# A change to a kernel

A Trainium2 kernel in Tile for eight cores. Each change is traced through the code before it is run; then its result is given, and at the end why.

## The inputs

From the reference program:

~~~python
kernel_name = 'mk_conv_attn_hybrid_d2_conv_nchw128_6d66e5'
~~~

The reference program's inputs, by name, type and shape, before any split over the cores:

~~~text
x: bfloat16 [8, 128, 56, 56]
L0_conv_offset_w: bfloat16 [18, 128, 3, 3]
L0_conv_offset_b: bfloat16 [18]
L0_conv_conv_w: bfloat16 [128, 128, 3, 3]
L1_attn_Wq: bfloat16 [128, 128]
L1_attn_Wk: bfloat16 [128, 128]
L1_attn_Wv: bfloat16 [128, 128]
L1_ffn_gate_w: bfloat16 [64, 128]
L1_ffn_gate_b: bfloat16 [64]
L1_ffn_weight1: bfloat16 [64, 129, 512]
L1_ffn_weight2: bfloat16 [64, 513, 128]
~~~

## The kernel

This version passes the check below. Parts that the changes do not touch are left out, as marked.

~~~python
import contextlib
import ml_dtypes
import numpy as np
import concourse.bass as bass
import concourse.tile as tile
from concourse import mybir
from concourse.libnrt import PhysicalAddress, get_dma_mask_from_physical, logical_to_physical_core_id
from concourse.kernels.custom_comms.mesh import tile_mesh_alltoall_device
F32 = mybir.dt.float32
BF16 = mybir.dt.bfloat16
FP16 = mybir.dt.float16
I32 = mybir.dt.int32
AF = mybir.ActivationFunctionType
ALU = mybir.AluOpType
AX = mybir.AxisListType
GROUPS = [list(range(8))]
H = W = 56
T = H * W
NT = 25
# ... lines 20 to 32 left out
def tok(i):
    return min(128, T - 128 * i)
# ... lines 35 to 40 left out
def const_tables():
# ... lines 42 to 99 left out
    half = np.zeros((128, 3, 128), np.float32)
# ... lines 101 to 121 left out
class Need:
    def __init__(self, eng, t=0.0, toks=(), bank=None, cols=0, rate=1.05, rank=None):
        self.eng, self.t, self.toks, self.bank, self.cols, self.rate, self.rank = eng, t, toks, bank, cols, rate, rank
class Plan:
# ... lines 126 to 128 left out
        self.at, self.eng = 0.0, None
# ... lines 130 to 139 left out
    def use(self, dur):
        self.now[self.eng] = self.at + dur
        return self.at + dur
# ... lines 143 to 160 left out
    def run(self):
        while self.tasks:
# ... lines 163 to 168 left out
            (self.at, _), self.eng, task = best
            self.step(task)
LAT = 0.2
# ... lines 172 to 174 left out
def kernel(tc, ins, outs):
    nc = tc.nc
    out = outs[0]
    tabs = {k: nc.inline_tensor(v, name="tab_" + k) for k, v in const_tables().items()}
    pid = nc.sync.partition_id()
    with contextlib.ExitStack() as st:
        const = st.enter_context(tc.sbuf_pool(name="const", bufs=1))
        keep = st.enter_context(tc.sbuf_pool(name="keep", bufs=1))
        nc.scalar.preload_act_table_set("natural_log_exp_and_others")
        x_sb = keep.tile([128, T], BF16, name="x_sb")
        xin = ins["x"].rearrange("b c h w -> (b c) (h w)")
        for i, eng in enumerate((nc.sync, nc.scalar, nc.sync, nc.scalar)):
            eng.dma_start(out=x_sb[:, 784 * i:784 * (i + 1)], in_=xin[:, 784 * i:784 * (i + 1)])
        def load(name, shape, dt, src, pool=const, eng=None):
            t = pool.tile(shape, dt, name=name)
            (eng or nc.sync).dma_start(out=t[:], in_=src)
            return t
        grp = load("grp", [128, 128], F32, tabs["grp"][:, :])
        ident = load("ident", [128, 128], BF16, tabs["eye"][:, :])
# ... lines 194 to 215 left out
        b2r = load("b2r", [8, 128], BF16, ins["L1_ffn_weight2"][:, 512, :])
        b1r = const.tile([32, 128], BF16, name="b1r")
        for e in range(8):
            nc.sync.dma_start(out=b1r[4 * e:4 * e + 4, :], in_=ins["L1_ffn_weight1"][e, 128, :].rearrange("(k p) -> k p", p=128))
        half = load("half", [128, 3, 128], F32, tabs["half"][:, :, :])
# ... lines 221 to 228 left out
        onesf = const.tile([128, 1], F32, name="onesf")
        nc.vector.memset(onesf[:], 1.0)
        gst = keep.tile([128, 6], F32, name="gst")
        flagv = keep.tile([128, 2], F32, name="flagv")
        badm = keep.tile([128, 8], BF16, name="badm")
        nc.gpsimd.memset(badm[:], 0.0)
        bade = keep.tile([128, 8, 8], BF16, name="bade")
        bads = keep.tile([1, 1], F32, name="bads")
        bad = keep.tile([1, 1], I32, name="bad")
        t1 = keep.tile([128, NT, 128], F32, name="t1")
        that = keep.tile([128, NT, 129], BF16, name="that")
        nc.vector.memset(that[:, :, 128:129], 1.0)
        thatT = keep.tile([128, T], BF16, name="thatT")
        qT = keep.tile([128, T], BF16, name="qT")
# ... lines 243 to 250 stand in the diff
                if relu:
                    nc.scalar.activation(dst, src, AF.Relu)
                else:
                    nc.scalar.copy(dst, src)
            elif relu:
                nc.vector.tensor_scalar(dst, src, 0.0, None, ALU.max)
            else:
                nc.vector.tensor_copy(dst, src)
        def layer_norm(srcs, dsts, times, pool):
            k, m = len(srcs), srcs[0].shape[0]
            bst = pool.tile([128, 4, 6], F32, name="bst")
            bmv = pool.tile([128, 4, 2], F32, name="bmv")
            rs = pool.tile([128, 4], F32, name="rs")
            for i, src in enumerate(srcs):
                yield Need("dve", times[i])
                nc.vector.bn_stats(bst[0:m, i, :], src)
                t = plan.use(0.2)
# ... lines 268 to 270 left out
            t = plan.use(0.1 + 0.075 * k)
            yield Need("act", t + LAT)
            nc.scalar.activation(rs[0:m, 0:k], bmv[0:m, 0:k, 1], AF.Ln, bias=epsc[0:m, :])
            t = plan.use(0.15)
            yield Need("act", t + 0.1)
            nc.scalar.activation(rs[0:m, 0:k], rs[0:m, 0:k], AF.Exp, scale=-0.5)
            t0 = plan.use(0.12) + LAT
            t = t0
            for i in range(k):
                yield Need("dve", t0)
                nc.vector.tensor_scalar(dsts[i], srcs[i], bmv[0:m, i, 0:1], rs[0:m, i:i + 1], ALU.subtract, ALU.mult)
                t = plan.use(0.25)
            return t
        def project(xo_tile, bank, pool, i0, i1, toks, gate, done):
            n_full = sum(tok(i) for i in range(i0, i1))
            p = None
            for i in range(i0, i1):
# ... lines 288 to 290 left out
                m = tok(i)
# ... lines 292 to 294 left out
                nc.tensor.matmul(dst, x_sb[:, 128 * i:128 * i + m], ident[:], start=False, stop=True)
                t = plan.use(0.68)
            pr = tok(i0)
            yield Need("ev", t + LAT, cols=512)
            copy_ev(t1[0:pr, i0:i1, :].rearrange("p i c -> p (i c)"), p[0:pr, 0:128 * (i1 - i0)])
            t = plan.evac(512) + LAT
            bank.give(t)
            t = yield from layer_norm([t1[0:tok(i), i, :] for i in range(i0, i1)], [that[0:tok(i), i, 0:128] for i in range(i0, i1)], [t] * 4, pool)
            yield Need("pe", t + LAT, (), bank)
            pt = bank.take([128, 1024], BF16)
            for i in range(i0, i1):
                m = tok(i)
                nc.tensor.transpose(pt[:, 128 * (i - i0):128 * (i - i0) + m], that[0:m, i, 0:128], ident[0:m, 0:m])
            t = plan.use(0.27)
            sl = slice(128 * i0, 128 * i0 + n_full)
# ... lines 310 to 316 left out
            t = plan.use(0.28)
# ... lines 318 to 322 left out
        def finish(i0, i1, po, t_po, po_bank, wk_p, stq, bank, gate, done):
            nq = sum(tok(i) for i in range(i0, i1))
            yield Need("ev", t_po + LAT, gate, cols=nq)
            osb = wk_p.tile([128, 512], BF16, name="osb")
            copy_ev(osb[:, 0:nq], po[:, 0:nq])
            t_o = plan.evac(nq) + LAT
# ... lines 329 to 332 left out
            for part in (its[0:2], its[2:4]):
                if not part:
                    continue
                m = tok(part[0])
# ... lines 337 to 340 left out
                t = plan.use(0.09 * len(part))
                z0, zn = part[0] - i0, len(part)
                for z, i in enumerate(part):
                    yield Need("dve", t + LAT)
                    if z == 0:
                        nc.vector.reciprocal(rd[0:m, z0:z0 + zn], pm[0:m, 0:129 * zn].rearrange("p (z c) -> p z c", c=129)[:, :, 128])
                        plan.use(0.08)
                        plan.at = plan.now["dve"]
                    nc.vector.scalar_tensor_tensor(t2b[0:m, i, :], pm[0:m, 129 * z:129 * z + 128], rd[0:m, z0 + z:z0 + z + 1], t1[0:m, i, :], ALU.mult, ALU.add)
                    times.append(plan.use(0.26))
                bank.give(times[-1] + LAT)
            t = yield from layer_norm([t2b[0:tok(i), i, :] for i in its], [h2[0:tok(i), i, :] for i in its], times, stq)
            yield Need("pe", t + LAT, (), bank)
            pt = bank.take([128, 1024], BF16)
            for i in its:
                m = tok(i)
                nc.tensor.transpose(pt[:, 128 * (i - i0):128 * (i - i0) + m], h2[0:m, i, :], ident[0:m, 0:m])
            t = plan.use(0.27)
            yield Need("ev", t + LAT, cols=nq, rate=0.56)
            hT = wk_p.tile([128, 512], BF16, name="hT")
            copy_ev(hT[:, 0:nq], pt[:, 0:nq])
            t = plan.evac(nq, 0.56) + LAT
            bank.give(t)
            yield Need("pe", t, (), bank)
            pl = bank.take([128, 512], F32)
            j, c0 = i0 // 4, 128 * (i0 % 4)
            h, g = 64 * (j % 2), j // 2
            nc.tensor.matmul(pl[:, 0:nq], gwT[:], hT[:, 0:nq])
            t = plan.use(nq * PE_COL + 0.02)
            yield Need("act", t + LAT)
            nc.scalar.activation(L[h:h + 64, 512 * g + c0:512 * g + c0 + nq], pl[h:h + 64, 0:nq], AF.Identity, bias=gbf[h:h + 64, :])
            t = plan.evac(nq) + LAT
# ... lines 373 to 380 stand in the diff
            cw2 = cs.enter_context(tc.sbuf_pool(name="cw2", bufs=2))
            xg_p = cs.enter_context(tc.sbuf_pool(name="xg_p", bufs=3))
            xw_p = cs.enter_context(tc.sbuf_pool(name="xw_p", bufs=3))
            ap_ = cs.enter_context(tc.sbuf_pool(name="ap", bufs=PT_BUFS))
            fin = cs.enter_context(tc.sbuf_pool(name="fin", bufs=2))
            st_p = cs.enter_context(tc.sbuf_pool(name="stp", bufs=3))
            st_f = cs.enter_context(tc.sbuf_pool(name="stf", bufs=3))
            ps_s = cs.enter_context(tc.psum_pool(name="ps_s", bufs=7))
            ps_o = cs.enter_context(tc.psum_pool(name="ps_o", bufs=1))
            xpad = cp.tile([128, 3472], BF16, name="xpad")
            xpv = xpad[:, 0:3364].rearrange("c (h w) -> c h w", h=58)
            nc.gpsimd.memset(xpad[:, 0:59], 0.0)
            nc.gpsimd.memset(xpad[:, 3305:3472], 0.0)
            nc.gpsimd.memset(xpad[:, 57:57 + 58 * 56].rearrange("c (h w) -> c h w", w=58)[:, :, 0:2], 0.0)
            F = cp.tile([128, 26, 96], FP16, name="F")
            nc.gpsimd.memset(F[:], 0.0)
            xim = x_sb.rearrange("c (h w) -> c h w", h=56)
            stats = cp.tile([128, 7, 6], F32, name="stats")
            for i in range(7):
                nc.vector.bn_stats(stats[:, i, :], x_sb[:, 448 * i:448 * (i + 1)])
            mv = cp.tile([128, 2], F32, name="mv")
            nc.vector.bn_aggr(mv[:], stats[:])
            ex = cp.tile([128, 2], F32, name="ex")
            nc.vector.scalar_tensor_tensor(ex[:, 1:2], mv[:, 0:1], mv[:, 0:1], mv[:, 1:2], ALU.mult, ALU.add)
# ... lines 405 to 408 left out
            nc.vector.tensor_tensor(gst[:, 2:3], gst[:, 0:1], gst[:, 0:1], ALU.mult)
            nc.vector.tensor_tensor(gst[:, 3:4], gst[:, 1:2], gst[:, 2:3], ALU.subtract)
            nc.scalar.activation(gst[:, 4:5], gst[:, 3:4], AF.Ln, bias=epsc[:])
            nc.scalar.activation(gst[:, 4:5], gst[:, 4:5], AF.Exp, scale=-0.5)
            rstd = gst[:, 4:5]
            nc.vector.scalar_tensor_tensor(gst[:, 5:6], gst[:, 0:1], -1.0, rstd, ALU.mult, ALU.mult)
            po = ps_s.tile([128, 1024], BF16, name="s")
            for n in range(9):
                nc.tensor.transpose(po[:, 18 * n:18 * n + 18], ow[:, :, n], ident[0:18, 0:18])
            wr = cp.tile([128, 9, 18], F32, name="wr")
            nc.vector.tensor_scalar(wr.rearrange("c n o -> c (n o)"), po[:, 0:162], rstd, None, ALU.mult)
            nc.vector.tensor_copy(wsp[:, :, 0:18], wr[:])
            nc.vector.tensor_sub(wsp[:, :, 18:36], wr[:], wsp[:, :, 0:18])
            nc.scalar.copy(xpv[:, 1:29, 1:57], xim[:, 0:28, :])
            nc.scalar.copy(xpv[:, 29:57, 1:57], xim[:, 28:56, :])
            mb = cp.tile([128, 9], F32, name="mb")
            nc.vector.tensor_copy(mb[:], gst[:, 0:1].to_broadcast([128, 9]))
            pb = ps_s.tile([128, 512], F32, name="s")
            nc.tensor.matmul(pb[0:9, 0:162], mb[:], wr.rearrange("c n o -> c (n o)"))
            bt = cp.tile([9, 9, 18], F32, name="bt")
            nc.vector.scalar_tensor_tensor(bt.rearrange("a n o -> a (n o)"), pb[0:9, 0:162], -1.0, bmask.rearrange("a n o -> a (n o)"), ALU.mult, ALU.mult)
            bs = cp.tile([9, 18], F32, name="bs")
            nc.vector.tensor_reduce(bs[:], bt.rearrange("a n o -> a o n"), axis=AX.X, op=ALU.add)
            nc.vector.tensor_copy(bcs[0:9, 0:18], bs[:])
            nc.vector.tensor_sub(bcs[0:9, 18:36], bs[:], bcs[0:9, 0:18])
            S_, O = Bank(ps_s, 7, "s"), Bank(ps_o, 1, "o")
            B = M = S_
            PT = Bank(ap_, PT_BUFS, "pT")
            def evacuate(bank, t, pairs, toks, rate=1.05, relu=False, give=True):
                for dst, src, cols in pairs:
                    yield Need("ev", t + LAT, cols=cols, rate=rate)
                    copy_ev(dst, src, relu)
# ... lines 441 to 461 left out
            def windows(b):
# ... lines 463 to 465 left out
                src = xim[:, 5 * b:5 * b + 11, 0:11]
                src = bass.AP(tensor=src.tensor, offset=src.offset, ap=[src.ap[0], [5, 10], [56, 11], [1, 11]])
# ... lines 468 to 480 left out
            def f32t(name, k):
                return cp.tile([128, 26, k], F32, name=name)
            def f16t(name, k):
                return cp.tile([128, 26, k], FP16, name=name)
            P, R, D_, FR = f32t("P", 18), f32t("R", 18), f32t("Dd", 18), f32t("FR", 18)
            fe, nw1, nw2, pk = f32t("fe", 9), f32t("nw1", 9), f32t("nw2", 9), f32t("pk", 9)
            NAB = f16t("NAB", 18)
# ... lines 488 to 492 left out
            def features(c):
# ... lines 494 to 534 left out
                yield from vop("D", big, lambda: v.tensor_tensor(D_[:, s], P[:, s], R[:, s], ALU.subtract), "R")
                yield from vop("FR", big, lambda: v.scalar_tensor_tensor(FR[:, s], D_[:, s], 0.0, D_[:, s], ALU.is_lt, ALU.add), "D")
                yield from vop("NAB", big, lambda: v.scalar_tensor_tensor(NAB[:, s], D_[:, s], 0.0, R[:, s], ALU.is_lt, ALU.subtract), "D")
                fy, fx, NA, NB = FR[:, s, y], FR[:, s, x], NAB[:, s, y], NAB[:, s, x]
# ... lines 539 to 609 left out
            def sample(b):
# ... lines 611 to 627 left out
                for z, (mms, n0, n1) in enumerate(units):
# ... lines 629 to 631 left out
                    c0 = mms[0][2]
# ... lines 633 to 655 left out
            def attend(x):
                i0, i1 = BLOCKS[x]
                q0, nq = 128 * i0, sum(tok(i) for i in range(i0, i1))
# ... lines 659 to 668 left out
                for a in range(0, i0, per):
                    units.append([(nq * z, i, 0, nq, False) for z, i in enumerate(range(a, min(a + per, i0)))])
                total = sum(len(g) for g in units)
                box = {"cnt": 0, "po": None, "first": units[0]}
                for k, g in enumerate(units):
                    yield Need("pe", 0.0, [quad[q] for q in range((i1 - 1) // 4 + 1)], B)
                    s_ps = B.take([128, 512], F32)
                    for col, i, qo, w, diag in g:
                        m = tok(i)
                        nc.tensor.matmul(s_ps[0:m, col:col + w], thatT[:, 128 * i:128 * i + m], qT[:, q0 + qo:q0 + qo + w])
                    te = plan.use(sum(z[3] * PE_COL for z in g))
                    chain_e.append(Tok())
                    chain_v.append(Tok())
                    plan.spawn(ATT, weigh(x, g, s_ps, te, box, total, len(chain_e) - 1))
            chain_e, chain_v = [Tok(0)], [Tok(0)]
            def weigh(x, g, s_ps, t, box, total, u):
                rows = tok(g[0][1])
# ... lines 686 to 688 left out
                nc.scalar.activation(pT[0:rows, 0:wide], s_ps[0:rows, 0:wide], AF.Exp)
# ... lines 690 to 692 left out
                for col, i, qo, w, diag in g:
                    if diag:
                        yield Need("pool", t)
                        m = tok(i)
                        wd = min(128, w, m)
                        nc.gpsimd.tensor_tensor(pT[0:m, col:col + wd], pT[0:m, col:col + wd], m01[0:m, 0:wd], ALU.mult)
                        t = plan.use(0.3) + LAT
                yield Need("pe", t, [chain_v[u - 1]], O if g is box["first"] else None)
# ... lines 701 to 703 left out
                for col, i, qo, w, diag in g:
                    nc.tensor.matmul(po[:, qo:qo + w], that[0:tok(i), i, 1:129], pT[0:tok(i), col:col + w], start=(box["cnt"] == 0), stop=(box["cnt"] == total - 1))
                    box["cnt"] += 1
                t = plan.use(sum(z[3] * PE_COL for z in g))
                PT.give(t + LAT)
                chain_v[u].hit(0.0)
                if box["cnt"] == total:
                    plan.spawn(FIN, finish(*BLOCKS[x], po, t, O, fin, st_f, S_, [fin_done[x - 2]] if x >= 2 else [], fin_done[x]))
            def setup_late():
                for k in (0, 5):
                    nn = range(k, min(k + 5, 9))
                    yield Need("pe", 0.0, [tokS[0]], S_)
                    pc = S_.take([128, 1024], BF16)
                    for i, n in enumerate(nn):
                        nc.tensor.transpose(pc[:, 128 * i:128 * i + 128], cw[:, :, n], ident[:])
                    t = plan.use(0.34)
                    yield Need("act", t + LAT)
                    nc.scalar.copy(cwT[:, nn[0]:nn[-1] + 1, :].rearrange("c n o -> c (n o)"), pc[:, 0:128 * len(nn)])
# ... lines 722 to 725 left out
                t = plan.use(0.07)
                yield Need("act", t + LAT)
                nc.scalar.activation(amat[:], pa[:, 0:128], AF.Copy, scale=float(128 ** -0.5))
# ... lines 729 to 731 left out
                yield Need("pool", 0.0, [pool0], rank=1.5)
                wvf = cp.tile([128, 1], F32, name="wvf")
                nc.gpsimd.tensor_copy(wvf[:], wv[:, 0:1])
                wvd = cp.tile([128, 128], BF16, name="wvd")
                nc.gpsimd.memset(wvd[:], 0.0)
                nc.gpsimd.tensor_scalar(wvd[:, 0:127], wv[:, 1:128], wvf[:], None, ALU.subtract)
                nc.gpsimd.tensor_copy(gbf[:], gb[:])
                t = plan.use(0.9) + LAT
                yield Need("pe", t, [], S_)
                pv = S_.take([128, 1024], BF16)
                nc.tensor.transpose(pv[:, 0:128], wvd[:], ident[:])
                nc.tensor.transpose(pv[:, 128:192], gw[:], ident[0:64, 0:64])
                t = plan.use(0.14)
                yield Need("act", t + LAT)
                nc.scalar.copy(wvx[:, 0:128], pv[:, 0:128])
                nc.scalar.copy(gwT[:, 0:64], pv[:, 128:192])
                nc.scalar.copy(gwT[:, 64:128], pv[:, 128:192])
# ... lines 749 to 755 stand in the diff
                pa = S_.take([128, 512], F32)
                nc.tensor.matmul(pa[:, 0:128], a8[:], a8[:])
                t = plan.use(0.25)
                a8b = cp.tile([128, 128], F32, name="a8b")
                yield Need("act", t + LAT)
                nc.scalar.copy(a8b[:], pa[:, 0:128])
                t = plan.evac(128) + LAT
                S_.give(t)
                yield Need("pe", t, [], S_)
                pa = S_.take([128, 512], F32)
                nc.tensor.matmul(pa[:, 0:128], a8b[:], a8b[:])
                t = plan.use(0.25)
                yield Need("act", t + LAT)
                nc.scalar.activation(a8[:], pa[:, 0:128], AF.Square, accum_out=flagv[:, 1:2])
# ... lines 770 to 772 left out
            def flag():
                fm = cp.tile([128, 1], F32, name="fm")
                yield Need("dve", 0.0, [*tokO, setup_done[1]])
                nc.vector.tensor_reduce(flagv[:, 0:1], OF[:], axis=AX.XY, op=ALU.max, apply_absolute_value=True)
                nc.vector.tensor_scalar(fm[:], flagv[:, 0:1], OFF_LIM, None, ALU.is_lt)
                t = plan.use(0.65)
                yield Need("pe", t + LAT, [], S_)
                pz = S_.take([128, 512], F32)
                nc.tensor.matmul(pz[0:1, 0:1], fm[:], onesf[:], start=True, stop=True)
                nc.tensor.matmul(pz[0:1, 1:2], flagv[:, 1:2], onesf[:], start=True, stop=True)
                t = plan.use(0.1)
                yield Need("dve", t + LAT)
                fl = cp.tile([1, 3], F32, name="fl")
                nc.vector.tensor_scalar(fl[:, 0:1], pz[0:1, 0:1], 127.5, None, ALU.is_gt)
                nc.vector.tensor_scalar(fl[:, 1:2], pz[0:1, 1:2], 1.0, None, ALU.is_lt)
                nc.vector.tensor_tensor(fl[:, 2:3], fl[:, 0:1], fl[:, 1:2], ALU.mult)
                nc.vector.tensor_scalar(badm[0:1, 0:1], fl[:, 2:3], -1.0, 1.0, ALU.mult, ALU.add)
                S_.give(plan.use(0.35) + LAT)
# ... lines 791 to 797 left out
            with tc.manual_schedule(engines={mybir.EngineType.PE, mybir.EngineType.Activation, mybir.EngineType.DVE, mybir.EngineType.Pool}):
# ... lines 799 to 808 left out
        def slow_conv():
            with contextlib.ExitStack() as cs:
# ... lines 811 to 814 left out
                xo = sp.tile([128, 9, T], BF16, name="xo_s")
                table = dp.tile([3600, 128], BF16, name="table")
                with contextlib.ExitStack() as c2:
# ... lines 818 to 821 left out
                    xn = q1.tile([128, T], BF16, name="xn")
                    nc.vector.tensor_scalar(xn[:], x_sb[:], gst[:, 4:5], gst[:, 5:6], ALU.mult, ALU.add)
                    xr = q1.tile([56, 56, 128], BF16, name="xr")
                    for y in range(56):
                        pt = ps.tile([128, 1024], BF16, name="pt")
                        nc.tensor.transpose(pt[0:56, 0:128], xn[:, 56 * y:56 * y + 56], ident[:])
# ... lines 828 to 831 left out
                with contextlib.ExitStack() as c2:
# ... lines 833 to 835 left out
                    with contextlib.ExitStack() as c3:
# ... lines 837 to 844 left out
                            po = ps.tile([128, 512], F32, name="pc")
# ... lines 846 to 857 left out
                        fy, fx = P[:, :, 0:9], P[:, :, 9:18]
# ... lines 859 to 869 left out
                        nc.vector.tensor_tensor(cw_[:, :, :, 2], fy, ox, ALU.mult)
                    for n in range(9):
                        xt = q1.tile([128, 3328], BF16, name="xt")
                        for t in range(26):
                            acc = sp2.tile([128, 128], F32, name="acc")
                            for k in range(3):
                                gk = sp2.tile([128, 128], BF16, name="gk%d" % k)
                                nc.gpsimd.indirect_dma_start(out=gk[:], out_offset=None, in_=table[:, :], in_offset=bass.IndirectOffsetOnAxis(ap=ci[:, t, n, k:k + 1], axis=0))
                                if k == 0:
                                    nc.vector.tensor_scalar(acc[:], gk[:], cw_[:, t, n, 0:1], None, ALU.mult)
                                else:
                                    nc.vector.scalar_tensor_tensor(acc[:], gk[:], cw_[:, t, n, k:k + 1], acc[:], ALU.mult, ALU.add)
# ... lines 882 to 884 left out
                            nc.tensor.transpose(pt[:, 0:128], ab[:], ident[:])
                            nc.scalar.copy(xt[:, 128 * t:128 * t + 128], pt[:, 0:128])
                        nc.vector.tensor_copy(xo[:, n, :].rearrange("c (h w) -> c h w", w=56), xt[:, 0:3248].rearrange("c (h w) -> c h w", w=58)[:, :, 0:56])
                bank = Bank(ps, 2, "pc")
                for i in range(0, NT, 4):
                    plan.spawn(0, project(lambda i, n: xo[:, 3 * (n % 3) + n // 3, 128 * i:128 * i + tok(i)], bank, sp2, i, min(i + 4, NT), lambda i: [], [], Tok()))
                    plan.run()
        def slow_attention():
            with contextlib.ExitStack() as cs:
# ... lines 894 to 898 left out
                for j in range(7):
                    po = ps_o.tile([128, 512], F32, name="po")
                    for i in range(4 * j, min(4 * j + 4, NT)):
                        m = tok(i)
                        n = 128 * i + m
                        sc = sp.tile([128, T], F32, name="sc")
                        for a in range(0, n, 512):
                            w = min(512, n - a)
                            pz = ps.tile([128, 512], F32, name="pz")
                            nc.tensor.matmul(pz[0:m, 0:w], qT[:, 128 * i:n], thatT[:, a:a + w])
                            nc.vector.tensor_copy(sc[0:m, a:a + w], pz[0:m, 0:w])
                        pz = ps.tile([128, 1024], BF16, name="pz")
                        nc.tensor.transpose(pz[0:m, 0:m], mneg[0:m, 0:m], ident[0:m, 0:m])
                        nc.vector.tensor_tensor(sc[0:m, 128 * i:n], sc[0:m, 128 * i:n], pz[0:m, 0:m], ALU.add)
                        mx = stq.tile([128, 1], F32, name="mx")
                        nc.vector.tensor_reduce(mx[0:m, :], sc[0:m, 0:n], axis=AX.X, op=ALU.max)
                        nc.vector.tensor_scalar(mx[0:m, :], mx[0:m, :], -1.0, None, ALU.mult)
                        pb = sp.tile([128, T], BF16, name="pb")
                        nc.scalar.activation(pb[0:m, 0:n], sc[0:m, 0:n], AF.Exp, bias=mx[0:m, :])
                        for k in range(i + 1):
                            w = tok(k)
                            pz = ps.tile([128, 1024], BF16, name="pz")
                            nc.tensor.transpose(pz[0:w, 0:m], pb[0:m, 128 * k:128 * k + w], ident[0:m, 0:m])
                            pk = sp.tile([128, 128], BF16, name="pk")
                            nc.vector.tensor_copy(pk[0:w, 0:m], pz[0:w, 0:m])
                            nc.tensor.matmul(po[:, 128 * (i - 4 * j):128 * (i - 4 * j) + m], that[0:w, k, 1:129], pk[0:w, 0:m], start=(k == 0), stop=(k == i))
                    plan.spawn(0, finish(4 * j, min(4 * j + 4, NT), po, 0.0, Bank(ps_o, 0, "po"), sp, stq, Bank(ps_m, 2, "m"), [], Tok()))
                    plan.run()
        def experts(exact, stream=None):
            with contextlib.ExitStack() as lt:
                late = lt.enter_context(tc.sbuf_pool(name="late", bufs=1))
                w1 = late.tile([128, 8, 512], BF16, name="w1")
                nc.sync.dma_start(out=w1[:], in_=ins["L1_ffn_weight1"][:, 0:128, :].rearrange("e d h -> d e h"))
                w2 = late.tile([128, 8, 4, 128], BF16, name="w2")
                for e in range(8):
                    nc.sync.dma_start(out=w2[:, e], in_=ins["L1_ffn_weight2"][e, 0:512, :].rearrange("(k p) o -> p k o", p=128))
                D = late.tile([128, 1600], BF16, name="D")
                pooled = late.tile([128, 64], BF16, name="pooled")
                recv1 = late.tile([128, 8, 8], BF16, name="recv1")
                send2 = late.tile([128, 8, 8], BF16, name="send2")
                recv2 = late.tile([128, 8, 8], BF16, name="recv2")
                outT = late.tile([128, T], BF16, name="outT")
                gath = late.tile([128, 8, T], BF16, name="gath")
                with contextlib.ExitStack() as cs:
                    fp = cs.enter_context(tc.sbuf_pool(name="fp", bufs=1))
                    fp2 = cs.enter_context(tc.sbuf_pool(name="fp2", bufs=2))
                    ps_f = cs.enter_context(tc.psum_pool(name="ps_f", bufs=4))
                    ps_1 = cs.enter_context(tc.psum_pool(name="ps_1", bufs=1))
                    ps_2 = cs.enter_context(tc.psum_pool(name="ps_2", bufs=2))
# ... lines 948 to 1060 stand in the diff
            (recv,) = cc.sems
            cc.remote_dma_broadcast_einops(bade[:], badm[:], remote_sem=recv, repeat="R p f -> S p R f")
            cc.wait_inc(recv, 16, acquire=[bade[:]])
        nc.gpsimd.tensor_tensor(bade[0:1, 0:4, 0:2], bade[0:1, 0:4, 0:2], bade[0:1, 4:8, 0:2], ALU.add)
        nc.gpsimd.tensor_tensor(bade[0:1, 0:2, 0:2], bade[0:1, 0:2, 0:2], bade[0:1, 2:4, 0:2], ALU.add)
        nc.gpsimd.tensor_tensor(bade[0:1, 0:1, 0:2], bade[0:1, 0:1, 0:2], bade[0:1, 1:2, 0:2], ALU.add)
        nc.gpsimd.tensor_tensor(bads[:], bade[0:1, 0, 0:1], bade[0:1, 0, 1:2], ALU.add)
        nc.gpsimd.tensor_scalar(bad[:], bads[:], 1.0, None, ALU.min)
        badv = nc.values_load(bad[0:1, 0:1], min_val=0, max_val=1)
        with tc.If(badv != 0, preferred_fallthrough_block=False):
            slow_conv()
            slow_attention()
            experts(True, "again")
CUTS = (0, 512, 1024, 1536, 2048, 2560, T)
def gather_out(tc, nc, out, outT, gath, pid, stream):
    outv = out.rearrange("b c h w -> c b (h w)")
    cuts = list(zip(CUTS[:-1], CUTS[1:]))
    with tc.collective(replica_groups=GROUPS, shared_outs=[gath[:]], sems=len(cuts), stream=stream) as cc:
        for arm in tc.SwitchCoreId([mybir.EngineType.Pool], n=512):
            rank = arm.logical % 8
            root = logical_to_physical_core_id(arm.logical - rank, arm.node_id_4 & 1, trn_type="TRN2")
            if rank == 0:
                cc.wait_entry_barrier(synchronizes=[gath[:]])
                inc = 0
                for r in range(1, 8):
                    ph = logical_to_physical_core_id(arm.logical + r, arm.node_id_4 & 1, trn_type="TRN2")
                    inc += bin(get_dma_mask_from_physical(ph, root)).count("1")
                for sem, (a, b) in zip(cc.sems, cuts):
                    cc.wait_inc(sem, inc, acquire=[gath[:, :, a:b]])
            else:
                mask = get_dma_mask_from_physical(arm.pa.phys, root)
                for sem, (a, b) in zip(cc.sems, cuts):
                    cc.remote_dma(gath[:, rank, a:b], outT[:, a:b], remote_sem=sem, pid=PhysicalAddress.from_phys(root).pnc, routing_id=arm.pa.rid, dma_engine_mask=mask)
    with tc.If(pid == 0):
        for a, b in cuts:
            nc.sync.dma_start(out=outv[:, 0, a:b], in_=outT[:, a:b])
        for a, b in cuts:
            nc.sync.dma_start(out=outv[:, 1:8, a:b], in_=gath[:, 1:8, a:b])
~~~

## The check

Each version is built for the chip and then run in the instruction-level simulator with its race detector on. The run must end, and the outputs must be finite and agree with the reference within bounds. A version can fail by a data race, a semaphore race, a deadlock, NaN or inf, wrong values, a read of memory that it has not written, or a refusal by the build. The simulator fills memory that was never written with NaN and refuses most reads of bytes that still belong to an earlier tile. Tile gives a tile its slot at its first write; tiles of one tag take their slots in the order in which the code first writes them, while other ready work may be reordered; a deadlock over slots is found when the kernel is built. The race detector takes semaphore waits and drains, with what follows from them, as order. Queue order serves between TensorE's matmuls and transposes, except in the row-tile case below; on another engine it does not order a compute instruction's write after an earlier compute instruction's read, whatever the distance. It also counts as data races, when nothing orders them, two engines on one PSUM bank and 32-partition quadrant, reads included; two matmuls from different row tiles of one tiling mode into one bank and quadrant; and two Pool instructions in which different Q7 cores both read or both write the same 16 partitions, the cores being counted from each operand's start partition. A wait on an engine's compute instruction covers its earlier compute instructions. Most reads of SBUF or PSUM bytes last written under another tensor's name are refused, padding included.

## Change 1, to the kernel above

~~~diff
--- before.py
+++ after.py
@@ -243,8 +243,14 @@
         t2b = keep.tile([128, NT, 128], BF16, name="t2b")
         h2 = keep.tile([128, NT, 128], BF16, name="h2")
         L = keep.tile([128, 1600], F32, name="L")
-        cand = keep.tile([128, 4, 8], F32, name="cand")
-        nc.vector.memset(cand[:], -3.0e38)
+        cand = keep.tile([128, 2, 4, 8], F32, name="cand")
+        nc.vector.memset(cand[:], 0.0)
+        nc.vector.memset(cand[64:128, 1, 3, :], -3.0e38)
+        pr = keep.tile([128, 1600], BF16, name="pr")
+        zs = keep.tile([128, 4], F32, name="zs")
+        nc.gpsimd.memset(zs[:], 0.0)
+        nms = keep.tile([128, 4], F32, name="nms")
+        nc.gpsimd.memset(nms[:], 3.0e38)
         plan = Plan()
         def copy_ev(dst, src, relu=False):
             if plan.eng == "act":
@@ -373,8 +379,14 @@
             bank.give(t)
             if i1 % 4 == 0 or i1 == NT:
                 yield Need("dve", t)
-                nc.vector.max(cand[h:h + 64, g, :], L[h:h + 64, 512 * g:512 * g + c0 + nq])
-                t = plan.use(0.6)
+                nc.vector.max(cand[h:h + 64, h // 64, g, :], L[h:h + 64, 512 * g:512 * g + c0 + nq])
+                t = plan.use(0.6) + 0.1
+                yield Need("dve", t)
+                nc.vector.tensor_scalar(nms[h:h + 64, g:g + 1], cand[h:h + 64, h // 64, g, 0:1], -1.0, None, ALU.mult)
+                t = plan.use(0.08) + LAT
+                yield Need("act", t, rank=55.0)
+                nc.scalar.activation(pr[h:h + 64, 512 * g:512 * g + c0 + nq], L[h:h + 64, 512 * g:512 * g + c0 + nq], AF.Exp, bias=nms[h:h + 64, g:g + 1], accum_out=zs[h:h + 64, g:g + 1])
+                plan.use(0.6)
             done.hit(t)
         with contextlib.ExitStack() as cs:
             cp = cs.enter_context(tc.sbuf_pool(name="cp", bufs=1))
@@ -749,7 +761,7 @@
                 nc.gpsimd.tensor_copy(wvx[:, 128:129], ident[:, 127:128])
                 S_.give(plan.evac(300) + LAT)
                 yield Need("pool", t, rank=4.0)
-                a8 = cp.tile([128, 128], F32, name="a8")
+                a8 = wr.rearrange("c n o -> c (n o)")[:, 0:128]
                 nc.gpsimd.tensor_scalar(a8[:], amat[:], 128.0 / SCORE_LIM, None, ALU.mult)
                 t = plan.use(0.5) + LAT
                 yield Need("pe", t, [], S_)
@@ -948,113 +960,151 @@
                     ps_3 = cs.enter_context(tc.psum_pool(name="ps_3", bufs=1))
                     ones64 = fp.tile([64, 128], F32, name="ones64")
                     nc.gpsimd.memset(ones64[:], 1.0)
-                    pc = ps_3.tile([128, 512], F32, name="w")
-                    for h in range(2):
-                        nc.tensor.matmul(pc[:, 32 * h:32 * h + 32], half[:, h, :], cand.rearrange("p g k -> p (g k)"))
-                    ca = fp.tile([128, 4, 2, 8], F32, name="ca")
-                    nc.vector.tensor_copy(ca.rearrange("p g h k -> p h g k"), pc[:, 0:64].rearrange("p (h g k) -> p h g k", h=2, g=4))
-                    caf = ca.rearrange("p g h k -> p (g h k)")
-                    top8 = fp.tile([128, 8], F32, name="top8")
-                    nc.vector.max(top8[:], caf)
-                    nmax = fp.tile([128, 1], F32, name="nmax")
-                    nc.vector.tensor_scalar(nmax[:], top8[:, 0:1], -1.0, None, ALU.mult)
-                    pr = fp.tile([128, 1600], BF16, name="pr")
-                    zs = fp.tile([128, 2], F32, name="zs")
-                    nc.gpsimd.memset(zs[:], 0.0)
-                    nc.scalar.activation(pr[:, 0:1536], L[:, 0:1536], AF.Exp, bias=nmax[:], accum_out=zs[:, 0:1])
-                    nc.scalar.activation(pr[0:64, 1536:1600], L[0:64, 1536:1600], AF.Exp, bias=nmax[0:64, :], accum_out=zs[0:64, 1:2])
-                    if exact:
-                        car = fp.tile([128, 4, 2, 8], F32, name="car")
-                        nc.vector.match_replace(car.rearrange("p g h k -> p (g h k)"), top8[:], caf, -3.0e38)
-                        nc.vector.tensor_scalar(car[:], car[:], -1.0e38, 3.0e38, ALU.is_gt, ALU.mult)
-                        lst = fp.tile([128, 4, 8], F32, name="lst")
+                    cnt = fp.tile([128, 4], F32, name="cnt")
+                    nc.gpsimd.memset(cnt[:], 0.0)
+                    pf = {}
+                    def residual(j, pool):
+                        pf[j] = pool.tile([128, 512], F32, name="pf")
+                        for i in range(4 * j, min(4 * j + 4, NT)):
+                            m = tok(i)
+                            nc.tensor.matmul(pf[j][:, 128 * (i - 4 * j):128 * (i - 4 * j) + m], t2b[0:m, i, :], ident[0:m, 0:m], start=(i == 4 * j), stop=False)
+                    with tc.manual_schedule(engines={mybir.EngineType.PE, mybir.EngineType.Activation, mybir.EngineType.DVE}):
+                        pc = ps_3.tile([128, 512], F32, name="pf")
+                        nc.tensor.matmul(pc[:, 0:64], half[:, 2, :], cand.rearrange("p h g k -> p (h g k)"))
+                        for j in range(4):
+                            residual(j, ps_f)
+                        top8 = fp.tile([128, 8], F32, name="top8")
+                        if exact:
+                            ca = fp.tile([128, 4, 2, 8], F32, name="ca")
+                            nc.vector.tensor_copy(ca.rearrange("p g h k -> p h g k"), pc[:, 0:64].rearrange("p (h g k) -> p h g k", h=2, g=4))
+                            caf = ca.rearrange("p g h k -> p (g h k)")
+                            nc.vector.max(top8[:], caf)
+                            car = fp.tile([128, 4, 2, 8], F32, name="car")
+                            nc.vector.match_replace(car.rearrange("p g h k -> p (g h k)"), top8[:], caf, -3.0e38)
+                            nc.vector.tensor_scalar(car[:], car[:], -1.0e38, 3.0e38, ALU.is_gt, ALU.mult)
+                            lst = fp.tile([128, 4, 8], F32, name="lst")
+                            for h in range(2):
+                                hs = slice(64 * h, 64 * h + 64)
+                                nc.vector.tensor_tensor(lst[hs], car[hs, :, h, :], ca[hs, :, h, :], ALU.add)
+                        else:
+                            nc.vector.max(top8[:], pc[:, 0:64])
+                        nmax = fp.tile([128, 1], F32, name="nmax")
+                        nc.vector.tensor_scalar(nmax[:], top8[:, 0:1], -1.0, None, ALU.mult)
+                        fx = fp.tile([128, 4], F32, name="fx")
+                        nc.scalar.activation(fx[:], nms[:], AF.Exp, bias=nmax[:], scale=-1.0)
+                        dgf = fp.tile([128, 4, 128], BF16, name="dgf")
+                        for g in range(4):
+                            nc.scalar.activation(dgf[:, g, :], ident[:], AF.Copy, scale=fx[:, g:g + 1])
+                        SEG = [(128, 512, 4, 128)] * 3 + [(64, 64, 1, 64)]
+                        dTs = []
+                        pp = ps_1.tile([128, 512], F32, name="pf")
+                        def select(g):
+                            hp, w, nt, m = SEG[g]
+                            gs = slice(512 * g, 512 * g + w)
+                            if exact:
+                                Lr = fp2.tile([128, 512], F32, name="Lr")
+                                nc.vector.match_replace(Lr[0:hp, 0:w], lst[0:hp, g, :], L[0:hp, gs], -3.0e38)
+                                nc.vector.scalar_tensor_tensor(D[0:hp, gs], Lr[0:hp, 0:w], -1.0e38, pr[0:hp, gs], ALU.is_lt, ALU.mult)
+                            else:
+                                nc.vector.scalar_tensor_tensor(D[0:hp, gs], L[0:hp, gs], top8[0:hp, 7:8], pr[0:hp, gs], ALU.is_ge, ALU.mult)
+                        def turn(g):
+                            hp, w, nt, m = SEG[g]
+                            pd = ps_2.tile([128, 512], F32, name="w")
+                            for t in range(nt):
+                                nc.tensor.matmul(pd[0:m, 128 * t:128 * t + hp], D[0:hp, 512 * g + 128 * t:512 * g + 128 * t + m], dgf[0:hp, g, 0:hp])
+                            dT = fp2.tile([128, 4, 128], BF16, name="dT%d" % g)
+                            src = pd[0:m, 0:128 * nt].rearrange("p (t e) -> p t e", e=128)[:, :, 0:hp]
+                            if g == 2:
+                                nc.vector.tensor_copy(dT[0:m, 0:nt, 0:hp], src)
+                            else:
+                                nc.scalar.copy(dT[0:m, 0:nt, 0:hp], src)
+                            dTs.append(dT)
+                        def pool_sum(g):
+                            hp, w, nt, m = SEG[g]
+                            for h in range(hp // 64):
+                                for t in range(nt):
+                                    nc.tensor.matmul(pp[:, 0:64], h2[0:m, 4 * (2 * g + h) + t, :], dTs[g][0:m, t, 64 * h:64 * h + 64], start=(g + h + t == 0), stop=(g == 3))
+                        for g in range(4):
+                            select(g)
+                        zf = fp.tile([128, 4], F32, name="zf")
+                        nc.vector.tensor_tensor(zf[:], zs[:], fx[:], ALU.mult)
+                        turn(0)
+                        turn(1)
+                        pool_sum(0)
+                        pz = ps_3.tile([128, 512], F32, name="pf")
+                        nc.tensor.matmul(pz[:, 0:4], half[:, 2, :], zf[:])
+                        Zs = fp.tile([128, 1], F32, name="Zs")
+                        nc.vector.tensor_reduce(Zs[:], pz[:, 0:4], axis=AX.X, op=ALU.add)
+                        rz = fp.tile([128, 1], F32, name="rz")
+                        nc.vector.reciprocal(rz[:], Zs[:])
+                        dg = fp.tile([128, 64], F32, name="dg")
+                        nc.vector.tensor_scalar(dg[0:64, :], half[0:64, 0, 0:64], rz[0:64, :], None, ALU.mult)
+                        turn(2)
+                        pool_sum(1)
+                        turn(3)
+                        pzb = ps_3.tile([128, 512], F32, name="pf")
+                        nc.tensor.matmul(pzb[:, 0:64], ones64[0:64, :], dg[0:64, :])
+                        rzb = fp.tile([128, 64], F32, name="rzb")
+                        nc.scalar.copy(rzb[:], pzb[:, 0:64])
+                        pool_sum(2)
+                        pool_sum(3)
+                        nc.vector.tensor_tensor(pooled[:], pp[:, 0:64], rzb[:], ALU.mult)
+                    tile_mesh_alltoall_device(tc, recv1[:], pooled.rearrange("p (s f) -> p s f", s=8), replica_groups=GROUPS, stream=stream)
+                    with tc.manual_schedule(engines={mybir.EngineType.PE, mybir.EngineType.Activation, mybir.EngineType.DVE}):
+                        ph = ps_2.tile([128, 32, 8], F32, name="w")
+                        nc.tensor.matmul(ph.rearrange("p a b -> p (a b)"), b1r[:], ident[0:32, 0:32].unsqueeze(2).to_broadcast([32, 32, 8]), start=True, stop=False)
+                        py = ps_2.tile([128, 8, 8], F32, name="w")
+                        nc.tensor.matmul(py.rearrange("p a b -> p (a b)"), b2r[:], ident[0:8, 0:8].unsqueeze(2).to_broadcast([8, 8, 8]), start=True, stop=False)
+                        residual(4, ps_1)
+                        residual(5, ps_3)
+                        rf = fp.tile([128, 4], F32, name="rf")
+                        nc.vector.tensor_scalar(rf[:], fx[:], rz[:], None, ALU.mult)
+                        for g in range(4):
+                            hp, w, nt, m = SEG[g]
+                            nc.vector.tensor_scalar(D[0:hp, 512 * g:512 * g + w], D[0:hp, 512 * g:512 * g + w], rf[0:hp, g:g + 1], None, ALU.mult)
+                        for e in range(8):
+                            for k in range(4):
+                                nc.tensor.matmul(ph[:, 4 * e + k, :], w1[:, e, 128 * k:128 * k + 128], recv1[:, :, e], start=False, stop=(e == 7 and k == 3))
+                        hg = fp.tile([128, 32, 8], BF16, name="hg")
+                        nc.scalar.activation(hg[:], ph[:], AF.Gelu)
+                        if not exact:
+                            junk = fp.tile([128, 512], BF16, name="junk")
+                            for g in range(4):
+                                hp, w, nt, m = SEG[g]
+                                nc.vector.tensor_scalar(junk[0:hp, 0:w], L[0:hp, 512 * g:512 * g + w], top8[0:hp, 7:8], None, ALU.is_ge, ALU.add, accum_out=cnt[0:hp, g:g + 1])
+                            pk = ps_2.tile([128, 512], F32, name="w")
+                            nc.tensor.matmul(pk[:, 0:4], half[:, 2, :], cnt[:])
+                            cs1 = fp.tile([128, 2], F32, name="cs1")
+                            nc.vector.tensor_reduce(cs1[:, 0:1], pk[:, 0:4], axis=AX.X, op=ALU.add)
+                            nc.vector.tensor_scalar(cs1[:, 1:2], cs1[:, 0:1], 8.0, None, ALU.is_equal)
+                        for e in range(8):
+                            for k in range(4):
+                                nc.tensor.matmul(py[:, e, :], w2[:, e, k, :], hg[:, 4 * e + k, :], start=False, stop=(e == 7 and k == 3))
+                        nc.vector.tensor_copy(send2.rearrange("p b e -> p e b"), py[:])
+                    tile_mesh_alltoall_device(tc, recv2[:], send2[:], replica_groups=GROUPS, stream=stream)
+                    with tc.manual_schedule(engines={mybir.EngineType.PE, mybir.EngineType.Activation, mybir.EngineType.DVE}):
+                        if not exact:
+                            pk = ps_2.tile([128, 512], F32, name="w")
+                            nc.tensor.matmul(pk[0:1, 0:1], cs1[:, 1:2], onesf[:])
+                            nc.vector.tensor_scalar(badm[0:1, 1:2], pk[0:1, 0:1], 127.5, None, ALU.is_lt)
+                        pz = ps_2.tile([128, 512], F32, name="w")
                         for h in range(2):
-                            hs = slice(64 * h, 64 * h + 64)
-                            nc.vector.tensor_tensor(lst[hs], car[hs, :, h, :], ca[hs, :, h, :], ALU.add)
-                    pp = ps_1.tile([128, 64], F32, name="pp")
-                    first = True
-                    for g in range(4):
-                        hp, w = (128, 512) if g < 3 else (64, 64)
-                        gs = slice(512 * g, 512 * g + w)
-                        if exact:
-                            Lr = fp2.tile([128, 512], F32, name="Lr")
-                            nc.vector.match_replace(Lr[0:hp, 0:w], lst[0:hp, g, :], L[0:hp, gs], -3.0e38)
-                            nc.vector.scalar_tensor_tensor(D[0:hp, gs], Lr[0:hp, 0:w], -1.0e38, pr[0:hp, gs], ALU.is_lt, ALU.mult)
-                        else:
-                            nc.vector.scalar_tensor_tensor(D[0:hp, gs], L[0:hp, gs], top8[0:hp, 7:8], pr[0:hp, gs], ALU.is_ge, ALU.mult)
-                        pd = ps_2.tile([128, 512], F32, name="w")
-                        m = min(128, w)
-                        nt = w // m
-                        for t in range(nt):
-                            nc.tensor.matmul(pd[0:m, 128 * t:128 * t + hp], D[0:hp, 512 * g + 128 * t:512 * g + 128 * t + m], ident[0:hp, 0:hp])
-                        dT = fp2.tile([128, 4, 128], BF16, name="dT")
-                        nc.scalar.copy(dT[0:m, 0:nt, 0:hp], pd[0:m, 0:128 * nt].rearrange("p (t e) -> p t e", e=128)[:, :, 0:hp])
-                        for h in range(hp // 64):
-                            for t in range(nt):
-                                i = 4 * (2 * g + h) + t
-                                nc.tensor.matmul(pp[:], h2[0:m, i, :], dT[0:m, t, 64 * h:64 * h + 64], start=first, stop=(g == 3))
-                                first = False
-                    pz = ps_3.tile([128, 512], F32, name="w")
-                    nc.tensor.matmul(pz[:, 0:2], half[:, 2, :], zs[:])
-                    Zs = fp.tile([128, 1], F32, name="Zs")
-                    nc.vector.tensor_reduce(Zs[:], pz[:, 0:2], axis=AX.X, op=ALU.add)
-                    rz = fp.tile([128, 1], F32, name="rz")
-                    nc.vector.reciprocal(rz[:], Zs[:])
-                    dg = fp.tile([128, 64], F32, name="dg")
-                    nc.vector.tensor_scalar(dg[0:64, :], half[0:64, 0, 0:64], rz[0:64, :], None, ALU.mult)
-                    pzb = ps_3.tile([128, 512], F32, name="w")
-                    nc.tensor.matmul(pzb[:, 0:64], ones64[0:64, :], dg[0:64, :])
-                    rzb = fp.tile([128, 64], F32, name="rzb")
-                    nc.scalar.copy(rzb[:], pzb[:, 0:64])
-                    nc.vector.tensor_tensor(pooled[:], pp[:], rzb[:], ALU.mult)
-                    tile_mesh_alltoall_device(tc, recv1[:], pooled.rearrange("p (s f) -> p s f", s=8), replica_groups=GROUPS, stream=stream)
-                    ph = ps_2.tile([128, 32, 8], F32, name="w")
-                    nc.tensor.matmul(ph.rearrange("p a b -> p (a b)"), b1r[:], ident[0:32, 0:32].unsqueeze(2).to_broadcast([32, 32, 8]), start=True, stop=False)
-                    for e in range(8):
-                        for k in range(4):
-                            nc.tensor.matmul(ph[:, 4 * e + k, :], w1[:, e, 128 * k:128 * k + 128], recv1[:, :, e], start=False, stop=(e == 7 and k == 3))
-                    hg = fp.tile([128, 32, 8], BF16, name="hg")
-                    nc.scalar.activation(hg[:], ph[:], AF.Gelu)
-                    py = ps_2.tile([128, 8, 8], F32, name="w")
-                    nc.tensor.matmul(py.rearrange("p a b -> p (a b)"), b2r[:], ident[0:8, 0:8].unsqueeze(2).to_broadcast([8, 8, 8]), start=True, stop=False)
-                    for e in range(8):
-                        for k in range(4):
-                            nc.tensor.matmul(py[:, e, :], w2[:, e, k, :], hg[:, 4 * e + k, :], start=False, stop=(e == 7 and k == 3))
-                    nc.vector.tensor_copy(send2.rearrange("p b e -> p e b"), py[:])
-                    tile_mesh_alltoall_device(tc, recv2[:], send2[:], replica_groups=GROUPS, stream=stream)
-                    pz = ps_2.tile([128, 512], F32, name="w")
-                    for h in range(2):
-                        nc.tensor.matmul(pz[64 * h:64 * h + 64, 0:128], recv2.rearrange("p r e -> p (r e)"), ident[:])
-                    oe = fp.tile([128, 128], BF16, name="oe")
-                    nc.vector.tensor_scalar(oe[:], pz[:, 0:128], rz[:], None, ALU.mult)
-                    for j in range(7):
-                        a, b = 4 * j, min(4 * j + 4, NT)
-                        w = min(512, T - 512 * j)
-                        pf = ps_f.tile([128, 512], F32, name="pf")
-                        for i in range(a, b):
-                            m = tok(i)
-                            nc.tensor.matmul(pf[:, 128 * (i - a):128 * (i - a) + m], t2b[0:m, i, :], ident[0:m, 0:m], start=(i == a), stop=False)
-                        hs = slice(64 * (j % 2), 64 * (j % 2) + 64)
-                        nc.tensor.matmul(pf[:, 0:w], oe[hs, :], D[hs, 512 * (j // 2):512 * (j // 2) + w], start=False, stop=True)
-                        if j % 2:
-                            nc.scalar.copy(outT[:, 512 * j:512 * j + w], pf[:, 0:w])
-                        else:
-                            nc.vector.tensor_copy(outT[:, 512 * j:512 * j + w], pf[:, 0:w])
-                    if not exact:
-                        cnt = fp.tile([128, 4], F32, name="cnt")
-                        nc.gpsimd.memset(cnt[:], 0.0)
-                        junk = fp.tile([128, 512], BF16, name="junk")
-                        for g in range(4):
-                            hp, w = (128, 512) if g < 3 else (64, 64)
-                            nc.vector.tensor_scalar(junk[0:hp, 0:w], L[0:hp, 512 * g:512 * g + w], top8[0:hp, 7:8], None, ALU.is_ge, ALU.add, accum_out=cnt[0:hp, g:g + 1])
-                        pk = ps_3.tile([128, 512], F32, name="w")
-                        nc.tensor.matmul(pk[:, 0:4], half[:, 2, :], cnt[:])
-                        cs1 = fp.tile([128, 2], F32, name="cs1")
-                        nc.vector.tensor_reduce(cs1[:, 0:1], pk[:, 0:4], axis=AX.X, op=ALU.add)
-                        nc.vector.tensor_scalar(cs1[:, 1:2], cs1[:, 0:1], 8.0, None, ALU.is_equal)
-                        pk = ps_3.tile([128, 512], F32, name="w")
-                        nc.tensor.matmul(pk[0:1, 0:1], cs1[:, 1:2], onesf[:])
-                        nc.vector.tensor_scalar(badm[0:1, 1:2], pk[0:1, 0:1], 127.5, None, ALU.is_lt)
+                            nc.tensor.matmul(pz[64 * h:64 * h + 64, 0:128], recv2.rearrange("p r e -> p (r e)"), ident[:])
+                        oe = fp.tile([128, 128], BF16, name="oe")
+                        nc.scalar.copy(oe[:], pz[:, 0:128])
+                        for j in range(7):
+                            w = min(512, T - 512 * j)
+                            if j == 6:
+                                residual(6, ps_f)
+                            hs = slice(64 * (j % 2), 64 * (j % 2) + 64)
+                            nc.tensor.matmul(pf[j][:, 0:w], oe[hs, :], D[hs, 512 * (j // 2):512 * (j // 2) + w], start=False, stop=True)
+                            if j == 0:
+                                nc.vector.tensor_copy(outT[:, 0:256], pf[j][:, 0:256])
+                                nc.scalar.copy(outT[:, 256:512], pf[j][:, 256:512])
+                            elif j % 2:
+                                nc.scalar.copy(outT[:, 512 * j:512 * j + w], pf[j][:, 0:w])
+                            else:
+                                nc.vector.tensor_copy(outT[:, 512 * j:512 * j + w], pf[j][:, 0:w])
                     gather_out(tc, nc, out, outT, gath, pid, stream)
         experts(False)
         with tc.collective(replica_groups=GROUPS, shared_outs=[bade[:]], sems=1, stream="flags") as cc:
~~~

### Trace

1. Hunks in diff order.
 - `cand` becomes [128, 2, 4, 8]. `pr` moves to pool `keep`, `zs` grows to [128, 4] there, and `nms` [128, 4] is new.
 - `finish` writes `cand[h:h + 64, h // 64, g, :]`, negates its first column into `nms`, and runs an Exp into `pr` with `accum_out` on `zs`.
 - `a8` becomes a view of `wr`.
 - `experts` is reordered under three `manual_schedule` blocks, with `residual`, `select`, `turn` and `pool_sum`. PSUM tags are `pf` in ps_f, ps_1 and ps_3, and `w` in ps_2. `dgf`, `fx`, `zf`, `rf` and `dT0` to `dT3` are new. `D` is scaled in place, and the evacuation of `pf[0]` is split.

2. `cand`: all zeros, then `cand[64:128, 1, 3, :]` is -3.0e38. For j=0, h=0 and g=0, rows 0:64 of slot 0 are written; for j=1, h=64, rows 64:128 of slot 1; for j=6, h=0 and g=3, slot 0. Does the single matmul with `half[:, 2, :]` still give each row all candidates? The table is in left-out lines, but the old code used the same slice to add `zs` and `cnt` over both halves, so it sums rows p and p±64. Each slot holds zero in the other half, so value plus zero returns the value. Slot 1, g=3 gives -3.0e38, the value for the absent j=7. The 64 columns equal the old 2x32 set.

3. `nms` starts at 3.0e38 and `zs` at 0. For j=0 rows 0:64, column 0 are written; for j=6 rows 0:64, column 3. Rows 64:128 of column 3 keep their initial values. `fx = exp(-nms + nmax)` there is exp of about -3e38. The Trainium skill says exp gives 0 far negative, so `zf` is 0·0 with no NaN. Elsewhere `fx` is exp(local max - global max), at most 1.

4. Who writes `pr` before `select`? For g=0..2 both halves write 512 columns; for g=3 only rows 0:64 and 64 columns are written, and `SEG[3]` reads exactly that. `finish` has no printed assignment to `pr`; `project` has its own local `pr = tok(i0)`, so the closure in `finish` sees the tile. The block end satisfies `c0 + nq` = 512, or 64 for j=6, and the `L` columns come from activations already issued.

5. Do the numbers agree? Old weights are exp(L - top)/Z. The new product is pr·fx = exp(L - gmax)·exp(gmax - top), the same value. `Zs` is the sum of zs·fx over halves and segments. `turn` multiplies by diagonal `dgf`, so `pp` is unnormalised and `rzb` divides by Z. For the output, `D` is scaled by `rf = fx·rz` while `oe` no longer carries rz. The factor is applied once in each direction. Extra bf16 roundings of `dgf` and `D` are small.

6. The in-place scale of `D` follows `turn` reading `D` on TensorE. Could it overwrite early? The write on VectorE depends on those reads, and Tile emits the wait for a write after a read. `rf` also needs `rz`, which comes late. The final matmuls read `D` after the scale through the same tracking.

7. `a8` on `wr`: 162 fp32 per row, so a 128-column slice fits. Readers of `wr` are the two VectorE wsp instructions and the matmul into `pb`, all emitted earlier; the GpSimd write gets its waits. The later reads of `a8` are through the name `wr`, which also holds the newest bytes. SBUF operand, GpSimd legal. Left-out lines could read `wr`, but the printed uses end before it.

8. Space: `keep` gains 3200 for `pr`, 128 for `cand` and two small tiles; `cp` loses 512. The total cannot be formed from the printed lines. In `experts`, four `dT` tags at two buffers take 8192 bytes against 2048, and `pr` has left `fp`; the cp pools are closed by then.

9. PSUM: ps_f 4, ps_1 1, ps_2 2 and ps_3 1 make eight banks with one tag each.
 - ps_3 passes pc, pz, pzb, pf[5]: the reader of pc is `max` (or the copy to `ca`), of pz the reduce, of pzb the ScalarE copy, each before the next first write.
 - ps_1 passes pp and then pf[4], after `pooled`.

10. Does a queue order cycle with ps_2's two slots? Order is pd0, pd1, pd2, pd3, ph, py, pk, pk, pz. TensorE issues turn(2) after pz, needing pd0 read by ScalarE. ScalarE issues fx, dgf, dT0, dT1, dT3, rzb, with nothing ahead of dT0 waiting on turn(2). VectorE issues dT2 after dg, which needs only pz. turn(3) needs pd1 free, read by dT1. In block two, pk needs ph's slot, freed by the Gelu, and ph's matmuls stand before pk; py's matmuls follow. VectorE's junk counts need only `L` and `top8`. In block three pk can take the first pk's slot, freed by the reduce into `cs1`, which its matmul waits for anyway. There is no cycle.

11. ps_f: pf[0..3] fill four slots, and `residual(6, ps_f)` stands after the matmul of j=5. Its slot is freed by both copies of pf[0], which need only the j=0 matmul. It closes.

12. Accumulation: `residual` starts only at i=4j, and later column ranges find clear bits and overwrite, then `oe` adds. Each open group has its own bank, so interleaving pk or `ph` matmuls clears nothing of theirs. `py` is opened by the bias matmul over all 64 columns before pk uses another bank.

13. Split evacuation: `nc.vector.tensor_copy(outT[:, 0:256], ...)` and `nc.scalar.copy(outT[:, 256:512], ...)` read one bank from two engines. The Trainium skill (PSUM page) makes even two reads a collision. Are they ordered? Tile serialises any same-bank pair of two engines within one tensor, and both name `pf[0]`, so the second waits. Manual scheduling fixes order, not the dependencies.

14. Operands: `max` reads PSUM with one tensor input; `scalar_tensor_tensor` inputs all start at partition 0; `tensor_tensor(pooled, pp, rzb)` takes one PSUM input. `AF.Copy` with `scale=fx[:, g:g + 1]` is a per-partition pointer, which the Trainium skill allows an ACTIVATE. `cnt` is zeroed by GpSimd before the counts.

15. Forecast: no fault is established. The riskiest new access is the two-engine read of `pf[0]`, closed by same-bank serialisation; behind it stand the unsummed attention-phase space and the Copy with pointer scale. The version is expected to pass.

Verdict before the run: it passes the check (chance of passing: 77 in 100).

### Result

The version passed the check.

## Why change 1 passed

A near version was refused by the build:

~~~text
ValueError: I-2852: Engine Pool is invalid for TensorScalarPtr instruction. Must be DVE. A scalar_tensor_tensor runs only on the Vector engine (DVE), and the compiler refuses the program. Use nc.vector.scalar_tensor_tensor
~~~

From that version to this one:

~~~diff
--- before.py
+++ after.py
@@ -762,5 +762,5 @@
                 S_.give(plan.evac(300) + LAT)
                 yield Need("pool", t, rank=4.0)
-                a8 = cp.tile([128, 128], F32, name="a8")
+                a8 = wr.rearrange("c n o -> c (n o)")[:, 0:128]
                 nc.gpsimd.tensor_scalar(a8[:], amat[:], 128.0 / SCORE_LIM, None, ALU.mult)
                 t = plan.use(0.5) + LAT
@@ -1007,6 +1007,5 @@
                                 nc.vector.scalar_tensor_tensor(D[0:hp, gs], Lr[0:hp, 0:w], -1.0e38, pr[0:hp, gs], ALU.is_lt, ALU.mult)
                             else:
-                                eng = nc.gpsimd if g == POOL_SEG else nc.vector
-                                eng.scalar_tensor_tensor(D[0:hp, gs], L[0:hp, gs], top8[0:hp, 7:8], pr[0:hp, gs], ALU.is_ge, ALU.mult)
+                                nc.vector.scalar_tensor_tensor(D[0:hp, gs], L[0:hp, gs], top8[0:hp, 7:8], pr[0:hp, gs], ALU.is_ge, ALU.mult)
                         def turn(g):
                             hp, w, nt, m = SEG[g]
@@ -1123,5 +1122,4 @@
             slow_attention()
             experts(True, "again")
-POOL_SEG = 1
 CUTS = (0, 512, 1024, 1536, 2048, 2560, T)
 def gather_out(tc, nc, out, outT, gath, pid, stream):
~~~

The easiest place to break was the selection step, which the change moves into `select`. Its masked product has three tensor or pointer inputs, `L[0:hp, gs]`, `top8[0:hp, 7:8]` and `pr[0:hp, gs]`. The line that keeps it legal is `nc.vector.scalar_tensor_tensor(D[0:hp, gs], L[0:hp, gs], top8[0:hp, 7:8], pr[0:hp, gs], ALU.is_ge, ALU.mult)`.

The near version had `eng = nc.gpsimd if g == POOL_SEG else nc.vector` with `POOL_SEG = 1`, so segment 1 went to Pool. The build answered "Engine Pool is invalid for TensorScalarPtr instruction. Must be DVE". The rule comes from that message: a `scalar_tensor_tensor` runs only on the Vector engine. The Pool instruction that stays, `nc.gpsimd.tensor_scalar(a8[:], amat[:], ...)`, is another operation.

The two versions also differ in `a8`, a tile of its own before and a view of `wr` now. The message does not concern it.

The other real risks close in the code. `pf[0]` is read by two engines, which Tile orders within one bank of one tensor. The unused half of `nms`, column 3, holds 3.0e38, so `fx` is 0 there and `zf` is 0. The in-place scaling of `D` waits for the matmuls of `turn` that read it.

On a chip. No chip run of this version is shown, and a pass in the simulator leaves that open.

The trace in hindsight. The forecast was right. The deciding step for legality is 14, but it tests `scalar_tensor_tensor` only for start partitions and never names the engine rule that the near version broke; the engine is right in the printed line. Steps 3, 5, 11 and 13 close the value, slot and bank risks.

In step 10 the ScalarE order holds: "ScalarE issues fx, dgf, dT0, dT1, dT3, rzb" is the order of the code, with dgf filled by four activations. Step 8 says "four `dT` tags at two buffers take 8192 bytes against 2048": 4 x 2 x 1024 is 8192, and 2 x 1024 is 2048, so it stands.

Step 2 inferred the `half` table, whose lines are left out, from the old code's use of the same slice; step 8 left space open. The pass settles both for the simulator.

To carry over. When a change moves or rewrites vector work, check each operation against the engine it is issued on: a `scalar_tensor_tensor` must be on the Vector engine, even for one segment of a loop.
